# A change to a kernel

A Trainium2 kernel in raw Bass. Each change is traced through the code before it is run; then its result is given, and at the end why.

## The inputs

From the reference program:

~~~python
kernel_name = 'mk_conv_preact_d2_conv_nchw256_140a3e'
~~~

The reference program's inputs, by name, type and shape:

~~~text
x: float32 [1, 256, 96, 96]
L0_conv_Wq: float32 [256, 256]
L0_conv_bq: float32 [256]
L0_conv_Wk: float32 [256, 256]
L0_conv_bk: float32 [256]
L0_conv_Wv: float32 [256, 256]
L0_conv_bv: float32 [256]
L1_conv_weight_matrix: float32 [2304, 256]
~~~

## The kernel

This version passes the check below. Parts that the changes do not touch are left out, as marked.

~~~python
from contextlib import ExitStack
import numpy as np
import concourse.bass as bass
from concourse import mybir
ALU = mybir.AluOpType
ACT = mybir.ActivationFunctionType
AX = mybir.AxisListType
F32 = mybir.dt.float32
F32R = mybir.dt.float32r
BF16 = mybir.dt.bfloat16
U16 = mybir.dt.uint16
P = 128
C, H, W = 256, 96, 96
HALVES = C // P
PIX = H * W
TILES = PIX // P
CHUNK = 512
CHUNKS = PIX // CHUNK
CT = CHUNK // P
PAIRS = CHUNKS // 2
VLEAD = CHUNKS - PAIRS - 1
GROUPS = 32
GC = C // GROUPS
MODS = 8
NB = 25
RC = 3 * P
RT = RC // P
RCH = PIX // RC
TRIPLES = MODS
MEMBERS = RCH // TRIPLES
ROUND = 2.0 ** 23
LOADS = 6
LOADW = PIX // LOADS
EXT_FIRST = 4
ACT_LOADS = (1, 2, 3, 4)
EPS = 1e-5
SBLK = 32
SK = 3 * SBLK
NK = 3 * HALVES
POS = 6
WT = 4
CR = 16
TR = CR // WT
CCH = H // CR
CW = CR * W
XR = CR + 2
VS = 3
YS = 20
def frequency_tables():
    def f32r(a):
        b = a.astype(np.float32).view(np.uint32).astype(np.uint64)
        b = (b + 0x7FF + ((b >> 12) & 1)) & 0xFFFFF000
        return b.astype(np.uint32).view(np.float32)
    def bf16_bits(a):
        b = a.astype(np.float32).view(np.uint32).astype(np.uint64)
        return ((b + 0x7FFF + ((b >> 16) & 1)) >> 16).astype(np.uint16)
    def bf16_value(bits):
        return (bits.astype(np.uint32) << 16).view(np.float32).astype(np.float64)
    def basis(n):
        a = 2 * np.pi * np.arange(n) / n
        return np.stack([np.ones(n), np.cos(a), np.sin(a), np.cos(2 * a), np.sin(2 * a)])
# ... lines 62 to 70 left out
    def even(b):
        return np.stack([b[0], 2 * b[1], 2 * b[2], b[3], b[4]])
    def odd(b):
        z = np.zeros_like(b[0])
        return np.stack([z, z, z, -b[4], b[3]])
# ... lines 76 to 79 left out
        hi = f32r(g)
        lo = f32r(g - hi)
# ... lines 82 to 84 left out
def small_constants():
    out = np.zeros((P, 2 * P + SK), np.float32)
    out[:, :P] = np.eye(P)
    out[:, P:2 * P] = np.kron(np.eye(P // GC), np.full((GC, GC), 1.0 / GC))
    for a in range(3):
        for b in range(3):
            for r in range(NB):
                out[a * SBLK + r, 2 * P + b * SBLK + r] = 1.0
    return out
def past(value):
    return not isinstance(value, int) or value > 0
def peeled(eng, count, body):
    body(0, True)
    with eng.Fori(1, count) as i:
        body(i, False)
def alternating(eng, body, lo, hi):
    if lo == 0:
        body(0, 0, 0)
        body(1, 1, 0)
    if hi > max(lo, 1):
        with eng.Fori(max(lo, 1), hi) as j:
            body(2 * j, 0, j)
            body(2 * j + 1, 1, j)
def build(nc, x, wqT, bq, wvT, bv, wconv, forward, inverse, consts, out):
    ctx = ExitStack()
    with ctx:
        def sb(name, shape, dt=F32):
            return ctx.enter_context(nc.sbuf_tensor(name, shape, dt))
        def sem(name):
            return ctx.enter_context(nc.semaphore(name))
        value = sb("value", [P, HALVES, PIX])
# ... lines 116 to 119 left out
        def fb(name, shape, dt=F32):
            return front.enter_context(nc.sbuf_tensor(name, shape, dt))
        with nc.sbuf_tensor("xn", [P, HALVES, PIX], F32) as xn:
# ... lines 123 to 132 left out
        scratch = fb("scratch", [P, 5632])
# ... lines 134 to 139 left out
        sq_re = scratch[:, 0:HALVES * RC]
        sq_im = scratch[:, HALVES * RC:2 * HALVES * RC]
        fq = scratch[:, 2 * HALVES * RC:5 * HALVES * RC].rearrange("p (u a n) -> p u a n", u=MEMBERS, a=HALVES)
        x_ring = scratch[:, 5 * HALVES * RC:5 * HALVES * RC + 3 * RC].rearrange("p (u n) -> p u n", u=3)
        mask_rep = scratch[:, 5 * HALVES * RC + 3 * RC:5 * HALVES * RC + 4 * RC].rearrange(
            "p (d g k) -> p d g k", d=RT, k=MODS)
        w_sum = fb("w_sum", [P, 2, C])
        w_exact = fb("w_exact", [P, 4, C])
        class_max = fb("class_max", [P, MEMBERS, MODS, RT])
        column_max = fb("column_max", [P, MEMBERS * MODS, RT])
        wq_sb = fb("wq_sb", [P, HALVES, C])
        cst = fb("cst", [P, 2 * P + SK])
        ident, group_mean, stacker = cst[:, 0:P], cst[:, P:2 * P], cst[0:SK, 2 * P:2 * P + SK]
        ident_b = fb("ident_b", [P, P], BF16)
        ones_b = fb("ones_b", [SK, P], BF16)
        bq_parts = fb("bq_parts", [SK, C], BF16)
        bq_cast = fb("bq_cast", [SK, C], BF16)
        stacked = fb("stacked", [SK, C], F32R)
        bv_sb = fb("bv_sb", [P, HALVES])
        stats = fb("stats", [P, HALVES, RCH, 6])
        shift = fb("shift", [P, 1])
        sums_x = fb("sums_x", [P, 3, len(ACT_LOADS)])
        mv = fb("mv", [P, HALVES, 2])
        gn_t = fb("gn_t", [P, 8, HALVES])
        ext = fb("ext", [P, 2, LOADS])
        qz = fb("qz", [P, 6, HALVES])
        front.close()
        v_ring = sb("v_ring", [P, VS, 2, TR, HALVES, W + 2], F32R)
        xc = sb("xc", [P, XR, HALVES, W])
        t_buf = sb("t_buf", [P, 2, TR, HALVES * W])
        v_buf = sb("v_buf", [P, 2, TR, HALVES * W])
        odd_b = sb("odd_b", [P, HALVES, TR, W])
        sum_b = sb("sum_b", [P, HALVES, TR, W])
        psum = ctx.enter_context(nc.psum_tensor("psum", [P, 8, CHUNK], F32))
        qT_ps = psum[:, 0:2].rearrange("p s n -> p (s n)").bitcast(BF16).rearrange(
            "p (s t c) -> p s t c", s=2, t=CT)
        v_ps = psum[:, 4:6]
        v_first_ps = [psum[:, 2 * c:2 * c + 2] for c in range(LOADW // CHUNK)]
        sums_ps = psum[:, 6]
        small_ps = psum[:, 7]
        field_ps = psum[:, 0:4, 0:RC].rearrange("p (f a) n -> p f a n", f=2)
        query_ps = psum[:, 4:4 + RT, 0:C]
        mask_ps = psum[:, 7, 0:RC]
        s_x = [[sem(f"x_in{a}_{i}") for i in range(LOADS)] for a in range(HALVES)]
        s_cst, s_wv, s_bias, s_fwd, s_wq = (sem(n) for n in (
            "cst_in", "wv_in", "bias_in", "fwd_in", "wq_in"))
        s_table = [sem(f"table_in{u}") for u in range(MEMBERS)]
        s_xr = [sem(f"x_again{u}") for u in range(3)]
        dve_step = sem("dve_step")
        s_prep, s_bq = sem("prep_done"), sem("bq_parts_step")
        s_ident = sem("bf16_identities")
        s_gps = sem("group_psum")
        s_gin = sem("group_in")
        s_var = sem("variance_ready")
        s_std = sem("std_ready")
        s_norm = sem("norm_ready")
        s_shift, s_sums = sem("shift_ready"), sem("shifted_sums")
        s_xn = [sem("xn_ready0"), sem("xn_ready1")]
        s_ext = sem("extrema_ready")
        s_qz = sem("level_scale_ready")
        s_abs, s_level, s_near, s_quant = (sem(n) for n in (
            "abs_ready", "level_ready", "nearest_ready", "quantised"))
        s_T, s_qT, s_dft = sem("transposed"), sem("qT_ready"), sem("sums_added")
        s_v, s_vout = sem("v_product"), sem("v_ready")
        s_ssb, s_stack_ps, s_stack = (sem(n) for n in ("sums_copied", "sums_stacked_psum", "sums_stacked"))
        s_field, s_sq, s_pow, s_fq = (sem(n) for n in (
            "field_ready", "squares_ready", "power_ready", "fq_ready"))
        s_query, s_qmax = sem("query_ready"), sem("query_reduced")
        s_col, s_rep, s_mT = sem("column_max_step"), sem("mask_spread"), sem("mask_transposed")
        s_gain, s_x1, s_stat2 = sem("gained"), sem("x1_ready"), sem("x1_counted")
        s_raw = [sem("raw_in_first"), sem("raw_in_last")]
        s_wexact, s_whi, s_wlo = sem("weight_exact"), sem("weight_hi"), sem("weight_lo")
# ... lines 212 to 217 left out
        def weight(n, p):
            if p < 4:
                return w_exact[:, p]
            return raw[:, bass.ds(n, 1), (0, 2)[p - 4]].rearrange("p o c -> p (o c)")
        def weight_part(n, p, part):
            return u_w[:, bass.ds(n, 1), p, part].rearrange("p o c -> p (o c)")
        def member(i, j):
            return bass.ds((i + TRIPLES * j) * RC, RC)
        def transformed(p):
            return v_buf[:, p % 2].rearrange("p t (k w) -> p (t k) w", w=W)
        def split_part(p, part):
            return v_ring[:, p % VS, part, :, :, 1:W + 1].rearrange("p t k w -> p (t k) w")
        def product(p, m):
            return psum[:, (HALVES * p + m) % 6, 0:TR * W].rearrange("p (t w) -> p t w", w=W)
        @block.sync
        def _(sp):
            for a in range(HALVES):
                for i in range(LOADS):
                    sp.dma_start(xn[:, a, i * LOADW:(i + 1) * LOADW],
                                 x[a * P:(a + 1) * P, i * LOADW:(i + 1) * LOADW]).then_inc(s_x[a][i], 16)
                if a == 0:
                    sp.dma_start(cst[:, :], consts).then_inc(s_cst, 16)
# ... lines 240 to 247 left out
            for n in range(NK):
                used = -(-(n + 1) * 3 * C // (CT * SK // 2))
                if used > CHUNKS:
                    sp.wait_ge(s_bq, 8)
                    sp.wait_ge(s_stack_ps, 1)
                sp.wait_ge(s_dft, min(used, CHUNKS))
                sp.dma_start(raw[:, n], wconv.rearrange("(a p) (s r o) -> a p s r o", p=P, s=3, r=3)[n // 3, :, n % 3]
                             ).then_inc(s_raw[used > CHUNKS], 16)
            def x_again(i, first):
                for n in range(MEMBERS * HALVES):
                    j, a = n // HALVES, n % HALVES
                    if past(6 * i + n - 2):
                        sp.wait_ge(s_x1, 6 * i + n - 2)
                    sp.dma_start(x_ring[:, n % 3], x[a * P:(a + 1) * P, member(i, j)]).then_inc(s_xr[n % 3], 16)
            sp.wait_ge(s_v, 2 * CHUNKS)
            peeled(sp, TRIPLES, x_again)
            with sp.Fori(0, CCH) as i:
                sp.wait_ge(s_y, YS * i + YS)
                sp.dma_start(out.rearrange("(a p) n -> p a n", p=P)[:, :, bass.ds(i * CW, CW)],
                             value[:, :, bass.ds(i * CW, CW)]).then_inc(s_stored, 16)
            sp.wait_ge(s_stored, 16 * CCH)
        @block.gpsimd
        def _(pool):
            def table(i, j):
                pool.dma_start(table_ring[:, j], inverse[:, bass.ds(i + TRIPLES * j, 1)].rearrange(
                    "k o f n -> k (o f) n")).then_inc(s_table[j], 16)
# ... lines 274 to 280 left out
            for c in range(LOADS):
                v = xn[:, 0, c * LOADW:(c + 1) * LOADW]
                pool.tensor_scalar(v, v, rstd[:, 0, 0:1], nbias[:, 0, 0:1], ALU.mult, ALU.add).then_inc(s_xn[0], 1)
            def residual(i, j):
                for a in range(HALVES):
                    n = HALVES * j + a
                    pool.wait_ge(s_xr[n % 3], 16 * (2 * i + n // 3 + 1))
                    pool.wait_ge(s_gain, 6 * i + n + 1)
                    v = value[:, a, member(i, j)]
                    pool.tensor_tensor(v, v, x_ring[:, n % 3], ALU.add).then_inc(s_x1, 1)
            def weights_lo(n, j):
                for k, p in enumerate(((4, 5), (0, 1), (2, 3))[j]):
                    pool.wait_ge(s_whi, 6 * n + 2 * j + k + 1)
                    pool.tensor_tensor(weight_part(n, p, 1), weight(n, p), weight_part(n, p, 0).bitcast(F32),
                                       ALU.subtract).then_inc(s_wlo, 1)
            def triple(i, tables=True, before=True, unit=None):
                for j in range(MEMBERS):
                    if tables:
                        pool.wait_ge(s_field, 3 * i + j + 1)
                        table(i + 1, j)
                    if before:
                        residual(i - 1, j)
                    if unit is not None:
                        weights_lo(unit, j)
            pool.wait_ge(s_bias, 16 * 4)
            done = 0
            for part in range(3):
# ... lines 308 to 313 left out
                if part < 2:
                    pool.tensor_tensor(bq_rest[0:SK, :], src[0:SK, :], bq_cast[:, :], ALU.subtract).then_inc(s_bq, 1)
                    pool.wait_ge(s_bq, done + 3)
                done += 3
# ... lines 318 to 322 left out
            triple(TRIPLES - 1, tables=False)
            triple(TRIPLES, tables=False)
            pool.wait_ge(s_norm, 3)
            for col in (0, W + 1):
# ... lines 327 to 329 left out
        def _(act):
            def std(n, lo, hi):
                act.wait_ge(s_var, n)
                act.activation(gn_t[:, 4, lo:hi], gn_t[:, 3, lo:hi], ACT.Sqrt).then_inc(s_std, 1)
            def normalise(i):
                v = xn[:, 1, i * LOADW:(i + 1) * LOADW]
                act.activation(v, v, ACT.Identity, bias=nbias[:, 0, 1:2], scale=rstd[:, 0, 1:2]).then_inc(s_xn[1], 1)
            def shifted_sums():
                act.wait_ge(s_shift, 1)
                for n, i in enumerate(ACT_LOADS):
                    act.wait_ge(s_x[1][i], 16)
                    for k, func in enumerate((ACT.Identity, ACT.Square)):
                        act.activation(value[:, k, n * LOADW:(n + 1) * LOADW], xn[:, 1, i * LOADW:(i + 1) * LOADW],
                                       func, bias=shift[:, :], accum_out=sums_x[:, k, n:n + 1]).then_inc(s_sums, 1)
            def absolute(c, slot):
                act.activation(level[:, slot], xn[:, :, bass.ds(c * CHUNK, CHUNK)], ACT.Abs).then_inc(s_abs, 1)
            def levels(c, slot, j, copy=True):
                if past(c - 1):
                    act.wait_ge(s_above, c - 1)
                if past(c - 1):
                    absolute(c, slot)
                act.wait_ge(s_abs, c + 1)
                for a in range(HALVES):
                    act.activation(level[:, slot, a], level[:, slot, a], ACT.Relu, bias=qz[:, 4, a:a + 1],
                                   scale=qz[:, 3, a:a + 1]).then_inc(s_level, 1)
                if copy:
                    v_copy(j + (VLEAD - 1), slot)
            def v_copy(c, m, banks=v_ps):
                act.wait_ge(s_v, 2 * c + m + 1)
                act.activation(value[:, m, bass.ds(c * CHUNK, CHUNK)], banks[:, m],
                               ACT.Identity, bias=bv_sb[:, m:m + 1]).then_inc(s_vout, 1)
            std(1, 0, 1)
            shifted_sums()
            std(2, 1, 2)
            act.wait_ge(s_norm, 2)
            act.wait_ge(s_bias, 16 * 4)
            act.wait_ge(s_sums, 2 * len(ACT_LOADS))
            for i in range(LOADS):
                normalise(i)
                if 1 <= i <= LOADW // CHUNK:
                    for m in range(HALVES):
                        v_copy(i - 1, m, v_first_ps[i - 1])
            with act.Fori(LOADW // CHUNK, VLEAD) as c:
                v_copy(c, 0)
                v_copy(c, 1)
            act.wait_ge(s_xn[0], LOADS)
            absolute(0, 0)
            absolute(1, 1)
            act.wait_ge(s_qz, 2)
            alternating(act, lambda c, slot, j: levels(c, slot, j, copy=False), 0, 1)
            alternating(act, levels, 1, PAIRS)
            v_copy(CHUNKS - 2, 0)
            v_copy(CHUNKS - 2, 1)
            v_copy(CHUNKS - 1, 0)
            def squares(i, j):
                n = 3 * i + j
                act.wait_ge(s_field, n + 1)
                if past(n):
                    act.wait_ge(s_pow, n)
                act.activation(sq_im.rearrange("p (a n) -> p a n", a=HALVES), field_ps[:, 1], ACT.Square
                               ).then_inc(s_sq, 1)
                if past(n):
                    act.wait_ge(s_fq, n)
                act.activation(sq_re.rearrange("p (a n) -> p a n", a=HALVES), field_ps[:, 0], ACT.Square
                               ).then_inc(s_sq, 1)
            def root(i, j):
                n = 3 * i + j
                act.wait_ge(s_pow, n + 1)
                if past(3 * n - 6):
                    act.wait_ge(s_query, 3 * n - 6)
                act.activation(fq[:, j].rearrange("p a n -> p (a n)"), sq_re, ACT.Sqrt).then_inc(s_fq, 1)
            def spread(i, j):
                act.wait_ge(s_col, 5 * i + 5)
                if past(3 * i + j):
                    act.wait_ge(s_mT, 3 * i + j)
                src = column_max.rearrange("p (k j) (d g) -> p j d g k", j=MEMBERS, g=1)[:, j]
                act.activation(mask_rep, src.broadcast_to([P, RT, P // MODS, MODS]), ACT.Copy).then_inc(s_rep, 1)
            def weights_hi(n, j):
                if j > 0:
                    act.wait_ge(s_wexact, 6 * n + 2 * j + 2)
                for p in ((4, 5), (0, 1), (2, 3))[j]:
                    act.activation(weight_part(n, p, 0), weight(n, p), ACT.Copy).then_inc(s_whi, 1)
            def triple(i, query=True, before=True, unit=None):
                for j in range(MEMBERS):
                    if query:
                        squares(i, j)
                    if before and j > 0:
                        spread(i - 1, j - 1)
                    elif before and past(i - 1):
                        spread(i - 2, MEMBERS - 1)
                    if isinstance(i, int) and i == 0 and j == 0:
                        v_copy(CHUNKS - 1, 1)
                    if query:
                        root(i, j)
                    if unit is not None:
                        weights_hi(unit, j)
            act.wait_ge(s_raw[0], 4 * 16)
            triple(0, before=False, unit=0)
            triple(1, unit=1)
            act.wait_ge(s_raw[1], 2 * 16)
            with act.Fori(2, NK) as i:
                triple(i, unit=i)
            with act.Fori(NK, TRIPLES) as i:
                triple(i)
            triple(TRIPLES, query=False)
            spread(TRIPLES - 1, MEMBERS - 1)
            std(3, 0, 2)
            act.wait_ge(s_norm, 3)
            act.wait_ge(s_zero, 3)
            def rows(c, lo, n, halves=(0, 1)):
                for k in halves:
                    src = value[:, k, bass.ds(c * CW + (lo - 1) * W, n * W)]
                    act.activation(xc[:, lo:lo + n, k, :], src.rearrange("p (h w) -> p h w", w=W), ACT.Identity,
                                   bias=nbias[:, 1, k:k + 1], scale=rstd[:, 1, k:k + 1]).then_inc(s_xc, 1)
            def next_rows(c, last=False):
                act.wait_ge(s_vt, POS * c)
                act.activation(xc[:, 0:2], xc[:, CR:XR], ACT.Copy).then_inc(s_halo, 1)
                act.wait_ge(s_halo, c + 1)
                if last:
                    act.activation(xc[:, XR - 1], zeros[:, :, :], ACT.Copy).then_inc(s_halo, 1)
                rows(c, 2, CR - 1 if last else CR)
            def hi(c, p, first=False):
                q = POS * c + p
                act.wait_ge(s_vt, q + 1)
                if not (first and p < VS):
                    act.wait_ge(s_m, 2 * q - 2 * VS + 2)
                act.activation(split_part(p, 0), transformed(p), ACT.Copy).then_inc(s_hi, 1)
            def copy_product(i, p, first):
                for m in range(HALVES):
                    act.wait_ge(s_m, 2 * (POS * i + p) + m + 1)
                    if p == 3 or not first:
                        act.wait_ge(s_y, YS * i + (8 if p == 3 else 0))
                    act.activation(odd_b[:, m], product(p, m), ACT.Copy).then_inc(s_e, 1)
            def conv_copies(i, first=False, before_last=False, last=False):
                for p in range(POS):
                    if p in (2, 4):
                        copy_product(i, p - 1, first)
                    if p < POS - 2:
                        hi(i, p + 2, first)
                    elif not last:
                        hi(i + 1, p + 2 - POS)
                    if p == 2 and not last:
                        next_rows(i + 1, before_last)
# ... lines 473 to 482 left out
        def _(pe):
            def group_sums(n, lo, hi):
                pe.wait_ge(s_gin, 2 * n + 1)
                pe.matmul(small_ps[:, 8 * n:8 * n + hi - lo], group_mean, mv[:, lo:hi, 0],
                          start=True, stop=True).then_inc(s_gps, 1)
                pe.wait_ge(s_gin, 2 * n + 2)
                pe.matmul(small_ps[:, 8 * n + 4:8 * n + 4 + hi - lo], group_mean, gn_t[:, 2, lo:hi],
                          start=True, stop=True).then_inc(s_gps, 1)
            def transposes(c, slot, j):
# ... lines 492 to 503 left out
                if past(c):
                    sums(c - 1, 1 - slot, start=isinstance(c, int) and c == 1)
            def sums(c, slot, start=False, stop=False):
                pe.wait_ge(s_qT, c + 1)
                for t in range(CT):
                    last = pe.matmul(sums_ps[0:SK, 0:C], fwd_sb[:, bass.ds((c * CT + t) * SK, SK)],
                                     qT[:, slot, t], start=start and t == 0, stop=stop and t == CT - 1)
                last.then_inc(s_dft, 1)
            def v_half(c, m):
                pe.wait_ge(s_vout, 2 * c + m - 1)
                for k in range(HALVES):
                    last = pe.matmul(v_ps[:, m], wv_sb[:, k, m * P:(m + 1) * P],
                                     xn[:, k, bass.ds(c * CHUNK, CHUNK)], start=k == 0, stop=k == HALVES - 1)
                last.then_inc(s_v, 1)
            pe.wait_ge(s_cst, 16)
            group_sums(0, 0, 1)
            def v_term(c, m, k):
                return pe.matmul(v_first_ps[c][:, m], wv_sb[:, k, m * P:(m + 1) * P],
                                 xn[:, k, c * CHUNK:(c + 1) * CHUNK], start=k == 0, stop=k == HALVES - 1)
# ... lines 523 to 532 left out
            pe.wait_ge(s_xn[0], LOADS)
            pe.wait_ge(s_xn[1], -(-VLEAD * CHUNK // LOADW))
            with pe.Fori(LOADW // CHUNK, VLEAD) as c:
                v_half(c, 0)
# ... lines 537 to 545 left out
            def fields(i, j):
                n = 3 * i + j
                pe.wait_ge(s_table[j], 16 * (i + 1))
                for part in (1, 0):
                    if past(2 * n - part):
                        pe.wait_ge(s_sq, 2 * n - part)
                    for a in range(HALVES):
                        last = pe.matmul(field_ps[:, part, a], stacked[:, a * P:(a + 1) * P],
                                         table_ring[:, j, part], start=True, stop=True)
                last.then_inc(s_field, 1)
            def query(i, j):
                n = 3 * i + j
                pe.wait_ge(s_fq, n + 1)
                for d in range(RT):
                    if past(3 * n + d - 2):
                        pe.wait_ge(s_qmax, 3 * n + d - 2)
                    for a in range(HALVES):
                        pe.matmul(query_ps[:, d], fq[:, j, a, d * P:(d + 1) * P], wq_sb[:, a, :],
                                  start=a == 0, stop=False)
                    pe.matmul(query_ps[:, d], ones_b[:, :], bq_parts[:, :], start=False, stop=True
                              ).then_inc(s_query, 1)
            def mask_transposes(i, j):
                pe.wait_ge(s_rep, 3 * i + j + 1)
                if past(6 * i + 2 * j):
                    pe.wait_ge(s_gain, 6 * i + 2 * j)
                for d in range(RT):
                    last = pe.transpose(mask_ps[:, d * P:(d + 1) * P],
                                        mask_rep[:, d].rearrange("p g k -> p (g k)"), ident)
                last.then_inc(s_mT, 1)
            def triple(i, last=False, before=True):
                for j in range(MEMBERS):
                    if j < MEMBERS - 1:
                        fields(i, j + 1)
                    elif not last:
                        fields(i + 1, 0)
                    if isinstance(i, int) and i == 0 and j == 0:
                        pe.wait_ge(s_vout, 2 * CHUNKS)
                    query(i, j)
                    if before:
                        mask_transposes(i - 1, j)
# ... lines 586 to 597 left out
            group_sums(2, 0, 2)
            def conv(i, first):
                for p in range(POS):
                    pe.wait_ge(s_lo, POS * i + p + 1)
                    for m in range(HALVES):
# ... lines 603 to 606 left out
                        elif p == 0 and not first:
                            pe.wait_ge(s_e, 4 * i - 1 + m)
                        elif not first:
                            pe.wait_ge(s_y, YS * i - (3 if p == 1 else 1) + m)
                        for n in range(NK):
                            for j, (wl, vl) in enumerate(((0, 0), (0, 1), (1, 0))):
                                last = pe.matmul(product(p, m).rearrange("p t w -> p (t w)"),
                                                 u_w[:, n, p, wl, m * P:(m + 1) * P],
                                                 v_ring[:, p % VS, vl, :, n // 3, n % 3:n % 3 + W],
                                                 start=n == 0 and j == 0, stop=n == NK - 1 and j == 2)
                        last.then_inc(s_m, 1)
            pe.wait_ge(s_wlo, POS * NK)
            peeled(pe, CCH, conv)
        @block.vector
        def _(dve):
            steps = [0]
            def step(ins):
                steps[0] += 1
                ins.then_inc(dve_step, 1)
                dve.wait_ge(dve_step, steps[0])
            def group_norm(layer, n, lo, hi, parts=CHUNKS):
                w = hi - lo
                row = [gn_t[:, j, lo:hi] for j in range(8)]
                for a in range(lo, hi):
                    ins = dve.bn_aggr(mv[:, a, :], stats[:, a, 0:parts].rearrange("p c s -> p (c s)"))
                ins.then_inc(s_gin, 1)
                dve.wait_ge(s_gin, 2 * n + 1)
                dve.wait_ge(s_gps, 2 * n + 1)
                mean = small_ps[:, 8 * n:8 * n + w]
                step(dve.tensor_tensor(row[0], mv[:, lo:hi, 0], mean, ALU.subtract))
                step(dve.tensor_copy(row[1], mean))
                step(dve.tensor_tensor(row[2], row[0], row[0], ALU.mult))
                dve.tensor_tensor(row[2], row[2], mv[:, lo:hi, 1], ALU.add).then_inc(s_gin, 1)
                dve.wait_ge(s_gps, 2 * n + 2)
                dve.tensor_scalar(row[3], small_ps[:, 8 * n + 4:8 * n + 4 + w], EPS, None, ALU.add
                                  ).then_inc(s_var, 1)
                dve.wait_ge(s_std, n + 1)
                dve.wait_ge(s_var, n + 1)
                step(dve.reciprocal(row[5], row[4]))
                step(dve.tensor_tensor(row[6], row[5], row[5], ALU.mult))
                step(dve.tensor_tensor(row[6], row[6], row[3], ALU.mult))
                step(dve.tensor_scalar(row[6], row[6], -0.5, 1.5, ALU.mult, ALU.add))
                step(dve.tensor_tensor(rstd[:, layer, lo:hi], row[5], row[6], ALU.mult))
                dve.scalar_tensor_tensor(nbias[:, layer, lo:hi], row[1], -1.0, rstd[:, layer, lo:hi],
                                         ALU.mult, ALU.mult).then_inc(s_norm, 1)
            def load_stats(a, i, at):
                dve.wait_ge(s_x[a][i], 16)
                for j in range(LOADW // CHUNK):
                    ins = dve.bn_stats(stats[:, a, at + j],
                                       xn[:, a, i * LOADW + j * CHUNK:i * LOADW + (j + 1) * CHUNK])
                return ins
            tuples = stats[:, 1].rearrange("p c (h s) -> p (c h) s", s=3)
            act_tuples = tuples[:, 12:12 + len(ACT_LOADS)]
            def act_stats():
                dve.wait_ge(s_sums, 2 * len(ACT_LOADS))
                step(dve.tensor_scalar(sums_x[:, 2], sums_x[:, 0], 1.0 / LOADW, None, ALU.mult))
                dve.tensor_scalar(act_tuples[:, :, 1], sums_x[:, 2], shift[:, :], None, ALU.subtract
                                  ).then_inc(dve_step, 1)
                steps[0] += 1
                step(dve.scalar_tensor_tensor(sums_x[:, 2], sums_x[:, 2], -1.0, sums_x[:, 0], ALU.mult, ALU.mult))
                step(dve.tensor_tensor(act_tuples[:, :, 2], sums_x[:, 1], sums_x[:, 2], ALU.add))
            def extrema_of(a, c):
                dve.wait_ge(s_xn[a], c + 1)
                for j, op in enumerate((ALU.max, ALU.min)):
                    dve.tensor_reduce(ext[:, j, bass.ds(c, 1)], xn[:, a, bass.ds(c * LOADW, LOADW)], AX.X, op,
                                      apply_absolute_value=True).then_inc(s_ext, 1)
            def level_scale(a):
                dve.wait_ge(s_ext, 2 * LOADS * (a + 1))
                z = [qz[:, j, a:a + 1] for j in range(6)]
                step(dve.tensor_reduce(z[0], ext[:, 0, 0:LOADS], AX.X, ALU.max))
                step(dve.tensor_reduce(z[1], ext[:, 1, 0:LOADS], AX.X, ALU.min))
                step(dve.tensor_tensor(z[2], z[0], z[1], ALU.subtract))
                step(dve.reciprocal(z[5], z[2]))
                step(dve.tensor_scalar(z[3], z[5], 255.0 * (1.0 + 2.0 ** -22), None, ALU.mult))
                dve.scalar_tensor_tensor(z[4], z[1], -1.0, z[3], ALU.mult, ALU.mult).then_inc(s_qz, 1)
            def flat(t):
                return t.rearrange("p a n -> p (a n)")
            def quantise(c, slot, j):
                dve.wait_ge(s_level, 2 * c + 2)
                if past(c - 1):
                    dve.wait_ge(s_T, c - 1)
                near, out_ = flat(nearest[:, slot]), flat(whole[:, slot])
                dve.tensor_scalar(near, flat(level[:, slot]), ROUND, -ROUND, ALU.add, ALU.add).then_inc(s_near, 1)
                dve.wait_ge(s_near, c + 1)
                dve.tensor_tensor(out_, flat(level[:, slot]), near, ALU.is_lt).then_inc(s_above, 1)
                if past(c):
                    copy_tiles(c - 1, 1 - slot)
                dve.wait_ge(s_above, c + 1)
                dve.tensor_tensor(out_, near, out_, ALU.subtract).then_inc(s_quant, 1)
            def copy_tiles(c, slot):
                dve.wait_ge(s_T, c + 1)
                if past(c - 1):
                    dve.wait_ge(s_dft, c - 1)
                dve.tensor_copy(qT[:, slot], qT_ps[:, slot]).then_inc(s_qT, 1)
            dve.memset(act_tuples[:, :, 0], float(LOADW)).then_inc(dve_step, 1)
            steps[0] += 1
            for i in range(LOADS):
                ins = load_stats(0, i, i * (LOADW // CHUNK))
            step(ins)
            group_norm(0, 0, 0, 1)
            step(load_stats(1, 0, 0))
            dve.tensor_scalar(shift[:, :], stats[:, 1, 0, 1:2], -1.0, None, ALU.mult).then_inc(s_shift, 1)
            dve.tensor_copy(ident_b[:, :], ident).then_inc(s_ident, 1)
            dve.wait_ge(s_shift, 1)
            with dve.Fori(0, EXT_FIRST) as c:
                extrema_of(0, c)
            step(load_stats(1, LOADS - 1, LOADW // CHUNK))
            act_stats()
            group_norm(0, 1, 1, 2, len(ACT_LOADS) // 2 + 2 * (LOADW // CHUNK))
            with dve.Fori(EXT_FIRST, LOADS) as c:
                extrema_of(0, c)
            level_scale(0)
            with dve.Fori(0, LOADS) as c:
                extrema_of(1, c)
            level_scale(1)
            alternating(dve, quantise, 0, PAIRS)
            copy_tiles(CHUNKS - 1, 1)
            dve.wait_ge(s_dft, CHUNKS)
            dve.tensor_copy(sums_sb[0:SK, :], sums_ps[0:SK, 0:C]).then_inc(s_ssb, 1)
            dve.wait_ge(s_stack_ps, 1)
            step(dve.tensor_copy(stacked[:, :], small_ps[0:SK, 0:C]))
            lo = slice(2 * SBLK, SK)
            dve.tensor_tensor(stacked[lo, :], small_ps[lo, 0:C], stacked[lo, :].bitcast(F32), ALU.subtract
                              ).then_inc(s_stack, 1)
            def power(c):
                dve.wait_ge(s_sq, 2 * c + 2)
                dve.tensor_tensor(sq_re, sq_re, sq_im, ALU.add).then_inc(s_pow, 1)
            def weights(n, part):
                g = [raw[:, bass.ds(n, 1), k].rearrange("p o c -> p (o c)") for k in range(3)]
                a, b = w_sum[:, 0], w_sum[:, 1]
                if part == 0:
                    if past(n):
                        dve.wait_ge(s_wexact, 6 * n)
                    dve.tensor_tensor(a, g[0], g[2], ALU.add).then_inc(s_wexact, 1)
                    dve.scalar_tensor_tensor(b, g[2], 4.0, g[0], ALU.mult, ALU.add).then_inc(s_wexact, 1)
                    return
                if part == 1:
                    dve.wait_ge(s_wexact, 6 * n + 2)
                    if past(n):
                        dve.wait_ge(s_wlo, 6 * n - 2)
                    dve.tensor_tensor(w_exact[:, 0], a, g[1], ALU.add).then_inc(s_wexact, 1)
                    dve.tensor_tensor(w_exact[:, 1], a, g[1], ALU.subtract).then_inc(s_wexact, 1)
                else:
                    if past(n):
                        dve.wait_ge(s_wlo, 6 * n)
                    for p, factor in ((2, 2.0), (3, -2.0)):
                        dve.scalar_tensor_tensor(w_exact[:, p], g[1], factor, b, ALU.mult, ALU.add
                                                 ).then_inc(s_wexact, 1)
            def query_max(i, j):
                n = 3 * i + j
                if past(5 * i):
                    dve.wait_ge(s_col, 5 * i)
                for d in range(RT):
                    dve.wait_ge(s_query, 3 * n + d + 1)
                    dve.tensor_reduce(class_max[:, j, :, d], query_ps[:, d].rearrange("p (c k) -> p k c", k=MODS),
                                      AX.X, ALU.max).then_inc(s_qmax, 1)
            def columns_of_two(i):
                dve.wait_ge(s_qmax, 9 * i + 9)
                if past(3 * i):
                    dve.wait_ge(s_rep, 3 * i)
                for lo, hi, src in ((1, MODS, slice(0, MODS - 1)), (0, 1, slice(MODS - 1, MODS))):
                    dve.tensor_tensor(column_max[:, lo:hi], class_max[:, 0, lo:hi], class_max[:, 1, src], ALU.max
                                      ).then_inc(s_col, 1)
            def columns_of_three(i):
                dve.wait_ge(s_col, 5 * i + 2)
                for lo, hi, src in ((2, MODS, slice(0, MODS - 2)), (0, 2, slice(MODS - 2, MODS))):
                    dve.tensor_tensor(column_max[:, lo:hi], column_max[:, lo:hi], class_max[:, 2, src], ALU.max
                                      ).then_inc(s_col, 1)
            def columns_again(i):
                dve.wait_ge(s_col, 5 * i + 4)
                copies = column_max[:, MODS:].rearrange("p (b s) d -> p b (s d)", b=MEMBERS - 1)
                dve.tensor_copy(copies, column_max[:, 0:MODS].rearrange("p (b s) d -> p b (s d)", b=1).broadcast_to(
                    [P, MEMBERS - 1, MODS * RT])).then_inc(s_col, 1)
            def gain(i, j, a):
                v = value[:, a, member(i, j)]
                dve.scalar_tensor_tensor(v, mask_ps, 1.0, v, ALU.add, ALU.mult).then_inc(s_gain, 1)
            def x1_stats(i, j):
                for a in range(HALVES):
                    dve.wait_ge(s_x1, 6 * i + 2 * j + a + 1)
                    dve.bn_stats(stats[:, a, bass.ds(i + TRIPLES * j, 1)].rearrange("p o s -> p (o s)"),
                                 value[:, a, member(i, j)]).then_inc(s_stat2, 1)
            def triple(i, query=True, last=False, before=True, unit=None, next_unit=None):
                for j in range(MEMBERS):
                    maxima = query and j == MEMBERS - 1
                    if query and not (last and maxima):
                        power(3 * i + j + 1)
                    if query:
                        query_max(i, j)
                    if before:
                        dve.wait_ge(s_mT, 3 * (i - 1) + j + 1)
                        gain(i - 1, j, 0)
                    if maxima:
                        columns_of_two(i)
                    if before:
                        gain(i - 1, j, 1)
                    if maxima:
                        columns_of_three(i)
                    if j == 0 and unit is not None:
                        weights(unit, 2)
                    elif maxima and next_unit is not None:
                        weights(next_unit, 0)
                    if maxima:
                        columns_again(i)
                    if maxima and next_unit is not None:
                        weights(next_unit, 1)
                    if before and j > 0:
                        x1_stats(i - 1, j - 1)
                    elif before and past(i - 1):
                        x1_stats(i - 2, MEMBERS - 1)
            power(0)
            dve.wait_ge(s_raw[0], 4 * 16)
            weights(0, 0)
            weights(0, 1)
            triple(0, before=False, unit=0, next_unit=1)
            triple(1, unit=1, next_unit=2)
            dve.wait_ge(s_raw[1], 2 * 16)
            with dve.Fori(2, NK - 1) as i:
                triple(i, unit=i, next_unit=i + 1)
            triple(NK - 1, unit=NK - 1)
            with dve.Fori(NK, TRIPLES - 1) as i:
                triple(i)
            triple(TRIPLES - 1, last=True)
            triple(TRIPLES, query=False)
            x1_stats(TRIPLES - 1, MEMBERS - 1)
            dve.wait_ge(s_stat2, 2 * RCH)
            group_norm(1, 2, 0, 2, RCH)
            def transform(c, p):
                d = [xc[:, j:j + WT * (TR - 1) + 1:WT].rearrange("p t k w -> p t (k w)") for j in range(6)]
                v, t1, t2 = v_buf[:, p % 2], t_buf[:, 0], t_buf[:, 1]
                steps = (2, 2, 4, 4, 5, 6)[p]
                first = isinstance(c, int) and c == 0
                if p == 0:
                    dve.wait_ge(s_xc, 2 * c + 1)
                if p in (0, 2, 4, 5) and not (first and p == 0):
                    dve.wait_ge(s_vt, POS * c + p)
                if p == 0:
                    dve.scalar_tensor_tensor(t1, d[2], -4.0, d[4], ALU.mult, ALU.add).then_inc(s_t, 1)
                    dve.scalar_tensor_tensor(t2, d[1], -4.0, d[3], ALU.mult, ALU.add).then_inc(s_t, 1)
                elif p == 2:
                    dve.tensor_tensor(t1, d[4], d[2], ALU.subtract).then_inc(s_t, 1)
                    dve.tensor_tensor(t2, d[3], d[1], ALU.subtract).then_inc(s_t, 1)
                elif p == 4:
                    dve.scalar_tensor_tensor(t1, d[2], -5.0, d[4], ALU.mult, ALU.add).then_inc(s_t, 1)
                elif p == 5:
                    dve.scalar_tensor_tensor(t2, d[3], -5.0, d[5], ALU.mult, ALU.add).then_inc(s_t, 1)
                dve.wait_ge(s_t, POS * c + steps)
                if not (first and p < 2):
                    dve.wait_ge(s_lo, POS * c + p - 1)
                if p == 0:
                    ins = dve.tensor_tensor(v, t1, t2, ALU.add)
                elif p == 1:
                    ins = dve.tensor_tensor(v, t1, t2, ALU.subtract)
                elif p in (2, 3):
                    ins = dve.scalar_tensor_tensor(v, t2, 2.0 if p == 2 else -2.0, t1, ALU.mult, ALU.add)
                else:
                    ins = dve.scalar_tensor_tensor(v, d[p - 4], 4.0, t1 if p == 4 else t2, ALU.mult, ALU.add)
                ins.then_inc(s_vt, 1)
            def split(c, p):
                dve.wait_ge(s_hi, POS * c + p + 1)
                dve.tensor_tensor(split_part(p, 1), transformed(p), split_part(p, 0).bitcast(F32), ALU.subtract
                                  ).then_inc(s_lo, 1)
            def out_rows(i, m, j, n=1):
                v = value[:, m, bass.ds(i * CW, CW)].rearrange("p (t j w) -> p j t w", j=WT, w=W)
                return v[:, j:j + 2 * n - 1:2]
            def add(i, m, j, term, factor):
                dst = out_rows(i, m, j).rearrange("p j t w -> p (j t) w")
                dve.scalar_tensor_tensor(dst, term, factor, dst, ALU.mult, ALU.add).then_inc(s_y, 1)
            def take(i, p, first=False):
                if p in (1, 3):
                    base = 8 * i + (0 if p == 1 else 4)
# ... lines 877 to 899 left out
                elif p in (4, 5):
                    for m in range(HALVES):
                        dve.wait_ge(s_m, 2 * (POS * i + p) + m + 1)
                        dve.wait_ge(s_y, YS * i + 16)
                        add(i, m, 0 if p == 4 else 3, product(p, m), 0.25 if p == 4 else 1.0)
            def conv_steps(i, first=False, last=False):
                for p in range(POS):
                    if p < 3:
# ... lines 908 to 933 left out
def kernel(x, L0_conv_Wq, L0_conv_bq, L0_conv_Wk, L0_conv_bk, L0_conv_Wv, L0_conv_bv, L1_conv_weight_matrix):
# ... lines 935 to 951 left out
    aps = {n: nc.dram_tensor(n, a.shape, mybir.dt.from_np(a.dtype), kind="ExternalInput").ap()
           for n, a in arrays.items()}
    out = nc.dram_tensor("out", (C, PIX), F32, kind="ExternalOutput").ap()
# ... lines 955 to 958 left out
~~~

## The check

Each version is built for the chip and then run in the instruction-level simulator with its race detector on. The run must end, and the outputs must be finite and agree with the reference within bounds. A version can fail by a data race, a semaphore race, a deadlock, NaN or inf, wrong values, a read of memory that it has not written, or a refusal by the build. The simulator fills memory that was never written with NaN and refuses most reads of bytes that still belong to an earlier tile.

## Change 1, to the kernel above

~~~diff
--- before.py
+++ after.py
@@ -157,7 +157,8 @@
         stacked = fb("stacked", [SK, C], F32R)
         bv_sb = fb("bv_sb", [P, HALVES])
         stats = fb("stats", [P, HALVES, RCH, 6])
-        shift = fb("shift", [P, 1])
+        sums_x1 = stats[:, 1, RCH // 2:].rearrange("p (k n) s -> p k (n s)", k=3)
+        shift = fb("shift", [P, 2])
         sums_x = fb("sums_x", [P, 3, len(ACT_LOADS)])
         mv = fb("mv", [P, HALVES, 2])
         gn_t = fb("gn_t", [P, 8, HALVES])
@@ -194,6 +195,7 @@
         s_std = sem("std_ready")
         s_norm = sem("norm_ready")
         s_shift, s_sums = sem("shift_ready"), sem("shifted_sums")
+        s_shift1, s_sums1 = sem("shift_ready_layer1"), sem("shifted_sums_layer1")
         s_xn = [sem("xn_ready0"), sem("xn_ready1")]
         s_ext = sem("extrema_ready")
         s_qz = sem("level_scale_ready")
@@ -340,7 +342,7 @@
                     act.wait_ge(s_x[1][i], 16)
                     for k, func in enumerate((ACT.Identity, ACT.Square)):
                         act.activation(value[:, k, n * LOADW:(n + 1) * LOADW], xn[:, 1, i * LOADW:(i + 1) * LOADW],
-                                       func, bias=shift[:, :], accum_out=sums_x[:, k, n:n + 1]).then_inc(s_sums, 1)
+                                       func, bias=shift[:, 0:1], accum_out=sums_x[:, k, n:n + 1]).then_inc(s_sums, 1)
             def absolute(c, slot):
                 act.activation(level[:, slot], xn[:, :, bass.ds(c * CHUNK, CHUNK)], ACT.Abs).then_inc(s_abs, 1)
             def levels(c, slot, j, copy=True):
@@ -386,6 +388,8 @@
                 act.wait_ge(s_field, n + 1)
                 if past(n):
                     act.wait_ge(s_pow, n)
+                if past(2 * n - 10):
+                    act.wait_ge(s_sums1, 2 * n - 10)
                 act.activation(sq_im.rearrange("p (a n) -> p a n", a=HALVES), field_ps[:, 1], ACT.Square
                                ).then_inc(s_sq, 1)
                 if past(n):
@@ -409,6 +413,15 @@
                     act.wait_ge(s_wexact, 6 * n + 2 * j + 2)
                 for p in ((4, 5), (0, 1), (2, 3))[j]:
                     act.activation(weight_part(n, p, 0), weight(n, p), ACT.Copy).then_inc(s_whi, 1)
+            def x1_sums(i, j):
+                if not past(i) and j == 0:
+                    act.wait_ge(s_shift1, 1)
+                act.wait_ge(s_x1, 6 * i + 2 * j + 2)
+                if past(6 * i + 2 * j):
+                    act.wait_ge(s_sums1, 6 * i + 2 * j)
+                for k, func in enumerate((ACT.Identity, ACT.Square)):
+                    act.activation(sq_im[:, k * RC:(k + 1) * RC], value[:, 1, member(i, j)], func, bias=shift[:, 1:2],
+                                   accum_out=sums_x1[:, k, bass.ds(i + TRIPLES * j, 1)]).then_inc(s_sums1, 1)
             def triple(i, query=True, before=True, unit=None):
                 for j in range(MEMBERS):
                     if query:
@@ -423,6 +436,10 @@
                         root(i, j)
                     if unit is not None:
                         weights_hi(unit, j)
+                    if before and j == MEMBERS - 1:
+                        x1_sums(i - 1, 0)
+                    elif before and past(i - 1):
+                        x1_sums(i - 2, j + 1)
             act.wait_ge(s_raw[0], 4 * 16)
             triple(0, before=False, unit=0)
             triple(1, unit=1)
@@ -433,6 +450,8 @@
                 triple(i)
             triple(TRIPLES, query=False)
             spread(TRIPLES - 1, MEMBERS - 1)
+            x1_sums(TRIPLES - 1, 1)
+            x1_sums(TRIPLES - 1, 2)
             std(3, 0, 2)
             act.wait_ge(s_norm, 3)
             act.wait_ge(s_zero, 3)
@@ -624,11 +643,11 @@
                 steps[0] += 1
                 ins.then_inc(dve_step, 1)
                 dve.wait_ge(dve_step, steps[0])
-            def group_norm(layer, n, lo, hi, parts=CHUNKS):
+            def group_norm(layer, n, lo, hi, parts):
                 w = hi - lo
                 row = [gn_t[:, j, lo:hi] for j in range(8)]
                 for a in range(lo, hi):
-                    ins = dve.bn_aggr(mv[:, a, :], stats[:, a, 0:parts].rearrange("p c s -> p (c s)"))
+                    ins = dve.bn_aggr(mv[:, a, :], stats[:, a, 0:parts[a - lo]].rearrange("p c s -> p (c s)"))
                 ins.then_inc(s_gin, 1)
                 dve.wait_ge(s_gin, 2 * n + 1)
                 dve.wait_ge(s_gps, 2 * n + 1)
@@ -657,14 +676,13 @@
                 return ins
             tuples = stats[:, 1].rearrange("p c (h s) -> p (c h) s", s=3)
             act_tuples = tuples[:, 12:12 + len(ACT_LOADS)]
-            def act_stats():
-                dve.wait_ge(s_sums, 2 * len(ACT_LOADS))
-                step(dve.tensor_scalar(sums_x[:, 2], sums_x[:, 0], 1.0 / LOADW, None, ALU.mult))
-                dve.tensor_scalar(act_tuples[:, :, 1], sums_x[:, 2], shift[:, :], None, ALU.subtract
+            def act_stats(layer, sums, dst, count):
+                step(dve.tensor_scalar(sums[:, 2], sums[:, 0], 1.0 / count, None, ALU.mult))
+                dve.tensor_scalar(dst[:, :, 1], sums[:, 2], shift[:, layer:layer + 1], None, ALU.subtract
                                   ).then_inc(dve_step, 1)
                 steps[0] += 1
-                step(dve.scalar_tensor_tensor(sums_x[:, 2], sums_x[:, 2], -1.0, sums_x[:, 0], ALU.mult, ALU.mult))
-                step(dve.tensor_tensor(act_tuples[:, :, 2], sums_x[:, 1], sums_x[:, 2], ALU.add))
+                step(dve.scalar_tensor_tensor(sums[:, 2], sums[:, 2], -1.0, sums[:, 0], ALU.mult, ALU.mult))
+                step(dve.tensor_tensor(dst[:, :, 2], sums[:, 1], sums[:, 2], ALU.add))
             def extrema_of(a, c):
                 dve.wait_ge(s_xn[a], c + 1)
                 for j, op in enumerate((ALU.max, ALU.min)):
@@ -703,16 +721,17 @@
             for i in range(LOADS):
                 ins = load_stats(0, i, i * (LOADW // CHUNK))
             step(ins)
-            group_norm(0, 0, 0, 1)
+            group_norm(0, 0, 0, 1, (CHUNKS,))
             step(load_stats(1, 0, 0))
-            dve.tensor_scalar(shift[:, :], stats[:, 1, 0, 1:2], -1.0, None, ALU.mult).then_inc(s_shift, 1)
+            dve.tensor_scalar(shift[:, 0:1], stats[:, 1, 0, 1:2], -1.0, None, ALU.mult).then_inc(s_shift, 1)
             dve.tensor_copy(ident_b[:, :], ident).then_inc(s_ident, 1)
             dve.wait_ge(s_shift, 1)
             with dve.Fori(0, EXT_FIRST) as c:
                 extrema_of(0, c)
             step(load_stats(1, LOADS - 1, LOADW // CHUNK))
-            act_stats()
-            group_norm(0, 1, 1, 2, len(ACT_LOADS) // 2 + 2 * (LOADW // CHUNK))
+            dve.wait_ge(s_sums, 2 * len(ACT_LOADS))
+            act_stats(0, sums_x, act_tuples, LOADW)
+            group_norm(0, 1, 1, 2, (len(ACT_LOADS) // 2 + 2 * (LOADW // CHUNK),))
             with dve.Fori(EXT_FIRST, LOADS) as c:
                 extrema_of(0, c)
             level_scale(0)
@@ -781,10 +800,15 @@
                 v = value[:, a, member(i, j)]
                 dve.scalar_tensor_tensor(v, mask_ps, 1.0, v, ALU.add, ALU.mult).then_inc(s_gain, 1)
             def x1_stats(i, j):
-                for a in range(HALVES):
-                    dve.wait_ge(s_x1, 6 * i + 2 * j + a + 1)
-                    dve.bn_stats(stats[:, a, bass.ds(i + TRIPLES * j, 1)].rearrange("p o s -> p (o s)"),
-                                 value[:, a, member(i, j)]).then_inc(s_stat2, 1)
+                dve.wait_ge(s_x1, 6 * i + 2 * j + 1)
+                dve.bn_stats(stats[:, 0, bass.ds(i + TRIPLES * j, 1)].rearrange("p o s -> p (o s)"),
+                             value[:, 0, member(i, j)]).then_inc(s_stat2, 1)
+                if not past(i) and j == 0:
+                    dve.wait_ge(s_x1, 2)
+                    first = gn_t[:, 0:3, :].rearrange("p a b -> p (a b)")
+                    step(dve.bn_stats(first, value[:, 1, 0:RC]))
+                    dve.tensor_scalar(shift[:, 1:2], first[:, 1:2], -1.0, None, ALU.mult
+                                      ).then_inc(s_shift1, 1)
             def triple(i, query=True, last=False, before=True, unit=None, next_unit=None):
                 for j in range(MEMBERS):
                     maxima = query and j == MEMBERS - 1
@@ -813,6 +837,7 @@
                         x1_stats(i - 1, j - 1)
                     elif before and past(i - 1):
                         x1_stats(i - 2, MEMBERS - 1)
+            step(dve.memset(tuples[:, 0:RCH, 0], float(RC)))
             power(0)
             dve.wait_ge(s_raw[0], 4 * 16)
             weights(0, 0)
@@ -828,8 +853,11 @@
             triple(TRIPLES - 1, last=True)
             triple(TRIPLES, query=False)
             x1_stats(TRIPLES - 1, MEMBERS - 1)
-            dve.wait_ge(s_stat2, 2 * RCH)
-            group_norm(1, 2, 0, 2, RCH)
+            dve.wait_ge(s_shift1, 1)
+            dve.wait_ge(s_sums1, 2 * RCH)
+            act_stats(1, sums_x1, tuples[:, 0:RCH], RC)
+            dve.wait_ge(s_stat2, RCH)
+            group_norm(1, 2, 0, 2, (RCH, RCH // 2))
             def transform(c, p):
                 d = [xc[:, j:j + WT * (TR - 1) + 1:WT].rearrange("p t k w -> p t (k w)") for j in range(6)]
                 v, t1, t2 = v_buf[:, p % 2], t_buf[:, 0], t_buf[:, 1]
~~~

### Trace

1. Hunks in order.
- `sums_x1`: view over `stats[:, 1, 12:24]`; `shift` becomes [P, 2].
- Two new semaphores, `s_shift1` and `s_sums1`.
- `shifted_sums` takes `shift[:, 0:1]` as bias.
- `squares` gains a wait on `s_sums1`.
- New `x1_sums` on ACT: writes `sq_im` and `sums_x1`; reads `value[:, 1]` and `shift[:, 1:2]`.
- ACT `triple` and its tail call `x1_sums`.
- `group_norm` takes a tuple `parts`.
- `act_stats` takes layer, sums, dst and count; its wait moves to the caller.
- Layer 0 callers are adapted.
- `x1_stats` keeps half 0 only, and at (0, 0) makes the layer 1 shift through `gn_t[:, 0:3]`.
- A memset fills 24 counts in `tuples`.
- The final waits become `s_shift1`, `s_sums1` at 48 and `s_stat2` at 24.

2. Shapes. RCH is 9216/384 = 24. `stats[:, 1, 12:]` is 12 × 6 = 72 floats, and with k=3, n is 4, so `sums_x1` is [P, 3, 24]. `tuples[:, 0:RCH]` covers 24 triples of 3 floats, which is chunks 0 to 11. Do tuples and sums overlap? No: chunks 0–11 against 12–23. `parts` of `(RCH, RCH // 2)` makes `bn_aggr` read 24 chunks of half 0 and 12 of half 1, exactly the tuples.

3. First writers. Counts come from `step(dve.memset(tuples[:, 0:RCH, 0], float(RC)))`, means and squares from `act_stats(1, ...)`. Sums 0 and 1 are written by `accum_out` at index i + 8j, covering 0..23 for i in 0..7. Row 2 is written by the first `step` before it is read. Layer 0 also used an uncleared `sums_x` as accumulator output, and its first access is that output, so the form overwrites. No unwritten byte is read in the printed uses. The memset follows the layer 0 `bn_aggr`, whose completion DVE awaited through `s_gin`.

4. Arithmetic. sums[0] is Σ(x − s) with shift = −s. The mean is sums[0]/384 minus shift, which restores s. The third field is Σ(x − s)² − mean·sum, the centred sum of squares, in the format layer 0 feeds to the same `bn_aggr`. The in-place update of `sums[:, 2]` follows a reader on the same engine with no wait between them, the form that layer 0 already used in the version that passes; the following `step` waits on both increments. Operands broadcast as [P, 24] with a [P, 1] scalar.

5. Which pairs does ACT issue? Number pairs q = 3i + j and iterations n likewise. `x1_sums(i - 1, 0)` at j=2 gives q = n − 5; `x1_sums(i - 2, j + 1)` at j=0,1 also gives q = n − 5. In `triple(1)`, j=0,1 are skipped since `past(0)` is false, and j=2 gives q=0 at n=5. At i=2: q = 1, 2, 3. `triple(8)` gives q = 19, 20, 21, and the tail gives 22 and 23. That is 24 pairs and 48 increments, matching `2 * RCH`.

6. Is `sq_im` safe as a dump? Its writers are `squares` and `x1_sums`; its reader is DVE `power`. `x1_sums` at iteration n comes after `root`, which waits `s_pow` at n + 1, so power n has read it. The next `squares` at n' waits `s_sums1` at 2n' − 10: at n'=6 that is 2, pair 0 only, already issued; at n'=23 it is 36, pairs 0..17, again just those issued (pair 17 at n=22). At n'=5 it is 0, skipped, and no pair exists yet. Successive pairs wait on `6 * i + 2 * j`, and the two activations of a pair write columns 0–383 and 384–767 of 768. In `triple(8)` no `squares` runs, and power 23 was awaited by the last root. Every write is ordered both ways.

7. Reads of `value`. `act.wait_ge(s_x1, 6 * i + 2 * j + 2)` covers both residuals of pair q: 2 for q=0, 48 for q=23. Pool increments `s_x1` in residual order on its FIFO queue. The next writers of that half are in the convolution, after DVE has waited for `s_sums1` at 48. The removed DVE waits on even `s_x1` counts are therefore replaced through ACT, and ACT's `rows` reads follow its own wait at 48.

8. Does the wait at q=0 hang? ACT stands in `triple(1)`, j=2, after `squares` n=5, `spread(0, 1)`, `root(1, 2)` and `weights_hi(1, 2)`. DVE reaches `x1_stats(0, 0)` in `triple(1)`, j=1, after `power(5)` (needs `s_sq` 12, supplied by that `squares`) and gain pair 1 (needs `s_mT` 2, thus `s_rep` 2, supplied by `spread(0, 1)`). Pool's residual 0 needs `s_gain` 2, from DVE j=0. None of these needs ACT beyond `x1_sums(0, 0)`. The Pool call lines between are partly left out.

9. A middle trip, n=12: pair 7 needs `s_x1` 16, residual 7, at Pool iteration 10, fed by DVE gain at iteration 10 and PE transposes at 10. Spread 7 was issued by ACT at iteration 11, and DVE iteration 10 needs `squares` 11. All precede ACT's point. At the tail, pair 23 needs spread(7, 2), which is printed before `x1_sums(TRIPLES - 1, 1)`. Pair 22 needs spread(7, 1), at `triple(8)`, j=2. No cycle appears.

10. The shift. `if not past(i) and j == 0` in both functions is true only for the integer i=0, so `step` is never traced inside a loop and its Python count stays valid. `first` is six contiguous floats of `gn_t`, the `bn_stats` width; `first[:, 1:2]` is a mean, as in layer 0. Earlier readers of `gn_t` rows 0–2 (PE, DVE) finished before layer 0's `s_norm`, which the later stages observed. Before `group_norm(1, ...)` rewrites them, `dve.wait_ge(s_shift1, 1)` orders the last read. Column 0 stays untouched.

11. Reuse after `front.close()`. `stats`, `shift` and scratch may underlie `v_ring` or `xc`. Their late users feed `s_sums1` and then `s_norm` 3, which ACT and Pool wait for before writing the convolution buffers. This closes the overlay hazard.

12. Legality and counts. `x1_sums` uses fp32 SBUF operands on ACT and [P, 1] biases; a slice of 384 is within the `bn_stats` sizes already used (512). Register offsets appear in `value` and `accum_out`; the Trainium skill does not say anything against that for an accumulator output. `s_sums1` and `s_shift1` each have one incrementing engine. `s_stat2` now receives 24, matching `RCH`; no other printed wait uses it. Space grows by 4 bytes; the total cannot be formed.

13. Weighing: the riskiest new access is the dump into `sq_im`, closed by `act.wait_ge(s_sums1, 2 * n - 10)` and the wait in `root`. No fault was met. The remaining risk is the register-addressed accumulator output and left-out lines. The forecast is that the version passes.

Verdict before the run: it passes the check (chance of passing: 86 in 100).

### Result

The version passed the check.

## Why change 1 passed

A near version failed with a data race:

~~~text
PsumBankConflict: PSUM bank conflict (core 0): Activation WRITE(psum) and the earlier PE WRITE(psum) both use PSUM bank 0, partitions 0-31, and nothing orders them: the earlier instruction is PE instruction #371 and engine Activation is only synchronized with PE instructions through #368.
Prior Instruction I-1779 :  PE Matmult wait:S[squares_ready]>=12 out=[dt.float32@psum_set:[[4096, 128], [1, 384]]] in=[dt.float32r@table_ring_set:[[2304, 96], [1, 384]], dt.float32r@stacked_set:[[256, 96], [1, 128]]] start_tensor_calc=True stop_tensor_calc=True tile_size=(128, 128) tile_position=(0, 0) 
[cut]
~~~

From that version to this one (the hunks that bear on the fault; 2 others are left out):

~~~diff
--- before.py
+++ after.py
@@ -182,5 +182,4 @@
         query_ps = psum[:, 4:4 + RT, 0:C]
         mask_ps = psum[:, 7, 0:RC]
-        unused_ps = psum[:, 0:3, RC:CHUNK]
         s_x = [[sem(f"x_in{a}_{i}") for i in range(LOADS)] for a in range(HALVES)]
         s_cst, s_wv, s_bias, s_fwd, s_wq = (sem(n) for n in (
@@ -390,4 +389,6 @@
                 if past(n):
                     act.wait_ge(s_pow, n)
+                if past(2 * n - 10):
+                    act.wait_ge(s_sums1, 2 * n - 10)
                 act.activation(sq_im.rearrange("p (a n) -> p a n", a=HALVES), field_ps[:, 1], ACT.Square
                                ).then_inc(s_sq, 1)
@@ -417,8 +418,8 @@
                     act.wait_ge(s_shift1, 1)
                 act.wait_ge(s_x1, 6 * i + 2 * j + 2)
+                if past(6 * i + 2 * j):
+                    act.wait_ge(s_sums1, 6 * i + 2 * j)
                 for k, func in enumerate((ACT.Identity, ACT.Square)):
-                    if past(6 * i + 2 * j + k):
-                        act.wait_ge(s_sums1, 6 * i + 2 * j + k)
-                    act.activation(unused_ps, value[:, 1, member(i, j)].rearrange("p (b n) -> p b n", b=3), func, bias=shift[:, 1:2],
+                    act.activation(sq_im[:, k * RC:(k + 1) * RC], value[:, 1, member(i, j)], func, bias=shift[:, 1:2],
                                    accum_out=sums_x1[:, k, bass.ds(i + TRIPLES * j, 1)]).then_inc(s_sums1, 1)
             def triple(i, query=True, before=True, unit=None):
~~~

The riskiest new access is where `x1_sums` puts the activation output that nobody needs; only `accum_out` matters. Here it goes to `sq_im`, in SBUF. `root` has already waited `act.wait_ge(s_pow, n + 1)`, so `power` has read that buffer. The next `squares` waits `act.wait_ge(s_sums1, 2 * n - 10)`, so it cannot write before the dump has finished.

The near version wrote the dump to `unused_ps = psum[:, 0:3, RC:CHUNK]`. Columns 384 to 511 are free of field data, but they share banks 0 to 2 with `field_ps`. The message shows PE writing 384 columns of bank 0 after `squares_ready` reached 12. That value fits `fields(2, 0)`, part 0, where `2 * n - part` is 12 with n = 6. Those squares are ACT's own at n = 5. After them ACT goes on to `x1_sums(0, 0)`, the likely other party, and its waits do not cover the newly released matmul (synchronised only through #368, against #371).

The deciding rule, from the message and the Trainium skill's PSUM page, is that conflict goes by bank and partitions, so disjoint columns do not help. Moving the dump to `sq_im` removes the PSUM write; the `s_sums1` wait in `squares` then orders its reuse.

On a chip. No chip run of this version is shown, and a pass in the simulator leaves that open.

The trace in hindsight. The forecast was right. Step 6 decided it: the dump in `sq_im` is ordered after `power` by `root`, and before the next `squares` by `s_sums1` (2 at n = 6, 36 at n = 23). Recounted, pairs follow n − 5, giving 24 pairs and 48 increments, and step 8's chain for pair 0 closes. Step 8 rested partly on left-out Pool call lines, and step 11 on allocations partly left out. The result settles, for the build and simulator, step 13's remaining risk of a register-addressed `accum_out`, and shows that the run ends without deadlock.

To carry over. When an activation is added only for its accumulator output, check where its discarded main output lands: free columns of a PSUM bank that PE still writes need ordering, and a reused SBUF scratch needs a wait after its last reader and before its next writer.
